# A change to a kernel

A Trainium2 kernel in raw Bass. Each change is traced through the code before it is run; then its result is given, and at the end why.

## The inputs

From the reference program:

~~~python
kernel_name = 'mk_sandwich_d1_jaxref_r4_1a8b54'
~~~

The reference program's inputs, by name, type and shape:

~~~text
L0_attn_x: float32 [16, 1024, 256]
L0_attn_w_in: float32 [256, 1024]
L0_attn_conv_w: float32 [512, 1, 4]
L0_attn_conv_b: float32 [512]
L0_attn_w_xproj: float32 [512, 32]
L0_attn_w_dt: float32 [512, 512]
L0_attn_b_dt: float32 [512]
L0_attn_A_log: float32 [512, 16]
L0_attn_D: float32 [512]
L0_attn_w_out: float32 [512, 256]
L0_attn_ln_g: float32 [256]
L0_attn_ln_b: float32 [256]
L0_ffn_Win: float32 [256, 64]
L0_ffn_bin_: float32 [64]
L0_ffn_W1: float32 [64, 16]
L0_ffn_b1: float32 [64, 16]
L0_ffn_W2: float32 [64, 16]
L0_ffn_b2: float32 [64]
L0_ffn_Wout: float32 [64, 256]
L0_ffn_bout: float32 [256]
~~~

## The kernel

This version passes the check below. Parts that the changes do not touch are left out, as marked.

~~~python
from contextlib import ExitStack
import concourse.bass as bass
from concourse import mybir
F32 = mybir.dt.float32
ALU = mybir.AluOpType
ACT = mybir.ActivationFunctionType
P = 128
B, L, DM = 16, 1024, 256
DI, NS, TAPS = 512, 16, 4
KM, KD = DM // P, DI // P
TT, TC = 256, 512
SUB = TT // P
TILES = B * L // TT
HALF = 8
SLOTS = HALF * KD
M, INNER = 64, 16
HH = INNER // 2
EPS = 1e-5
EXP_CAP = 2.0 ** 60
RING = 8
PAIR = 2
ROWS = 4
DT_AT = (0, 1, 4, 5, 6, 7, 8, 9, 10, 11, 11, 12, 12, 13, 14, 14)
BC_AT = (2, 2, 3, 3)
XH_AT = (15, 15, 16, 16, 18, 19, 20, 21)
CONV_AT = (20, 20, 21, 22, 22, 23, 23, 24, 24, 25, 26, 26, 27, 28, 28, 29)
Z_AT = (25, 27, 29, 30)
PROJ_AT = (15, 16, 17, 17, 18, 18, 19, 19)
LAG_B, LAG_SCAN, LAG_POST, LAG_FFN, LAG_STORE = 1, 3, 5, 6, 7
def at(slots, s):
    return [j for j, slot in enumerate(slots) if slot == s]
def bass_mamba_mlp_sandwich(nc, x, w_in, conv_w, conv_b, w_xproj, w_dt, b_dt, A_log, D, w_out,
                            ln_g, ln_b, Win, bin_, W1, b1, W2, b2, Wout, bout, out):
    with ExitStack() as ctx:
        def sb(name, *shape):
            return ctx.enter_context(nc.sbuf_tensor(name, list(shape), F32))
        def sem(name):
            return ctx.enter_context(nc.semaphore(name))
        b_rows = nc.dram_tensor("b_rows", [TILES, NS, TT], F32).ap()
        gates = nc.dram_tensor("gates", [TILES, P, SUB * DI], F32).ap()
        w_in_sb = sb("w_in_sb", P, KM, 2 * DI)
        w_dt_sb = sb("w_dt_sb", P, KD, DI)
        w_x_sb = sb("w_x_sb", P, KD, 2 * NS)
# ... lines 44 to 51 left out
        d_sb = sb("d_sb", P, KD)
        g_sb = sb("g_sb", P, KM)
        beta_sb = sb("beta_sb", P, KM)
        win_sb = sb("win_sb", P, KM, 2 * M)
        bin_sb = sb("bin_sb", P, 1)
        w1_sb = sb("w1_sb", P, HH)
        b1_sb = sb("b1_sb", P, HH)
        b1f = sb("b1f", P, HH)
        w2_sb = sb("w2_sb", P, HH)
        w2_diag = sb("w2_diag", P, HH, M)
        b2_sb = sb("b2_sb", M, 1)
        wout_sb = sb("wout_sb", M + 1, DM)
# ... lines 64 to 72 left out
        xn = sb("xn", P, SUB, DM)
        xnT = sb("xnT", P, KM, TT)
        xraw = sb("xraw", P, KD, TAPS - 1 + TT)
        tails = sb("tails", P, 5, KD, TAPS - 1)
# ... lines 77 to 100 left out
        x1 = sb("x1", P, 2, SUB, DM)
        x1_stats = sb("x1_stats", P, SUB, 6)
        x1_mv = sb("x1_mv", P, SUB, 2)
        x1_std = sb("x1_std", P, 2, SUB)
        x1n = sb("x1n", P, SUB, DM)
        x1nT = sb("x1nT", P, KM, TT)
        hid = sb("hid", P, 2, TT)
        gT = sb("gT", M + 1, TT)
        f_stats = sb("f_stats", P, SUB, 6)
        f_mv = sb("f_mv", P, SUB, 2)
        f_std = sb("f_std", P, 2, SUB)
        f_shift = sb("f_shift", P, SUB)
        fo = sb("fo", P, SUB, DM)
        x2 = sb("x2", P, SUB, DM)
        def bank(name):
            return ctx.enter_context(nc.psum_tensor(name, [P, 512], F32))
        hT_bank = [bank("hT0"), bank("hT1")]
        lo_bank, hi_bank = bank("lo_bank"), bank("hi_bank")
        mix0, mix1 = bank("mix0"), bank("mix1")
        post_bank, ffn_bank = bank("post_bank"), bank("ffn_bank")
        weights_in = sem("weights_in")
        waits_taken = sem("waits_taken")
# ... lines 123 to 185 left out
        x1_step = sem("x1_step")
        x1_rstd = sem("x1_rstd")
        x1n_ready = sem("x1n_ready")
        x1T_done = sem("x1T_done")
        x1nT_ready = sem("x1nT_ready")
        s_done = sem("s_done")
        hid_ready = sem("hid_ready")
        hid_used = sem("hid_used")
        gT_ready = sem("gT_ready")
        f_done = sem("f_done")
        f_step = sem("f_step")
        f_rstd = sem("f_rstd")
        f_shifted = sem("f_shifted")
        fo_ready = sem("fo_ready")
        x2_ready = sem("x2_ready")
        out_stored = sem("out_stored")
        def wait(eng, s, value):
            if not isinstance(value, int) or value > 0:
                eng.wait_ge(s, value)
        def take_waits(pool):
            pool.sem_inc(waits_taken, 1)
# ... lines 207 to 212 left out
        def over_iterations(eng, body):
            for lo, hi in zip(edges, edges[1:]):
                stages = {
                    "next_x": lo + 1 < TILES,
                    "prep_a": 0 <= lo < TILES,
                    "prep_b": LAG_B <= lo < TILES + LAG_B,
                    "scan": LAG_SCAN <= lo < TILES + LAG_SCAN,
                    "before": LAG_SCAN < lo < TILES + LAG_SCAN,
                    "drain": lo == TILES + LAG_SCAN,
                    "post": LAG_POST <= lo < TILES + LAG_POST,
                    "ffn": LAG_FFN <= lo < TILES + LAG_FFN,
                    "store": LAG_STORE <= lo,
                }
# ... lines 226 to 230 left out
        def adds(s, stages, i, before):
            return (stages["scan"] and (i > 0 or stages["before"])) or (stages["drain"] and i == 0)
# ... lines 233 to 299 left out
        def _(pool):
# ... lines 301 to 314 left out
            def body(it, st):
                tile_x, tile_a, tile_b, half = it + 1, it, it - LAG_B, it - LAG_SCAN
                tile_p, tile_f, tile_o = it - LAG_POST, it - LAG_FFN, it - LAG_STORE
                for s in range(SLOTS):
                    i, d = s // KD, s % KD
                    if st["store"] and s == 3:
                        pool.wait_ge(fo_ready, tile_o + 1)
                        wait(pool, out_stored, 16 * tile_o)
                        take_waits(pool)
                        pool.tensor_tensor(x2[:, :, :], x1[:, tile_o % 2, :, :], fo[:, :, :], ALU.add).then_inc(x2_ready, 1)
                    if st["next_x"] and s == 12:
                        pool.wait_ge(x_step, tile_x + 1)
                        v = x_norm[:, tile_x % 8, 2:6]
# ... lines 328 to 333 left out
                        pool.tensor_copy(xraw[:, :, 0:TAPS - 1], tails[:, tile_a % 4, :, :]).then_inc(head_ready, 1)
                    if st["prep_a"] and s == 27:
                        pool.wait_ge(xraw_ready, 2 * tile_a + 2)
                        pool.wait_ge(head_ready, tile_a + 1)
                        take_waits(pool)
                        pool.tensor_copy(tails[:, tile_a % 4 + 1, :, :], xraw[:, :, TT:TT + TAPS - 1]).then_inc(tail_saved, 1)
                    if st["prep_b"] and s in (18, 23):
                        q = (s == 23)
                        pool.wait_ge(dt_ready, 2 * tile_b + 1 + q)
                        pool.wait_ge(xb_ready, tile_b + 1)
                        if q == 0:
                            if st["scan"]:
                                wait(pool, inp_ready, (tile_b - 2) // 2 * (2 * SLOTS))
                        t0 = (tile_b % 2) * TT
                        take_waits(pool)
                        pool.tensor_tensor(u_sb[:, tile_b // 2 % 2, 2 * q:2 * q + 2, bass.ds(t0, TT)],
                                           dt_sb[:, tile_b // 2 % 2, 2 * q:2 * q + 2, bass.ds(t0, TT)],
                                           xb[:, 2 * q:2 * q + 2, :], ALU.mult).then_inc(u_ready, 1)
                    if st["post"] and s == 10:
                        pool.wait_ge(gate_in, 16 * tile_p + 16)
                        pool.wait_ge(acc_done, ((tile_p // 2) * NS + NS - 1) * 4 + (tile_p % 2) * SUB + SUB)
                        wait(pool, ygT_done, 2 * tile_p)
                        take_waits(pool)
                        pool.tensor_tensor(yg[:, :, :], acc[:, bass.ds((tile_p % 4) * SUB, SUB), :],
                                           gate_r[:, :, :], ALU.mult).then_inc(yg_ready, 1)
                    if st["post"] and s == 26:
                        pool.wait_ge(r_step, 2 * tile_p + 2)
                        pool.tensor_tensor(r_std[:, 1, :], r_std[:, 0, :], minus_half[:, 0:SUB], ALU.pow).then_inc(r_rstd, 1)
                    if st["post"] and s == 28:
                        pool.wait_ge(rn_ready, tile_p + 1)
                        pool.wait_ge(xr_in, 16 * tile_p + 16)
                        wait(pool, x2_ready, tile_p - 1)
                        take_waits(pool)
                        pool.tensor_tensor(x1[:, tile_p % 2, :, :], xr[:, :, :], rn[:, :, :], ALU.add).then_inc(x1_ready, 1)
                    if st["post"] and s == 31:
                        pool.wait_ge(x1_step, tile_p + 1)
                        pool.tensor_tensor(x1_std[:, 1, :], x1_std[:, 0, :], minus_half[:, 0:SUB], ALU.pow).then_inc(x1_rstd, 1)
                    if st["ffn"] and s == 21:
                        pool.wait_ge(f_step, tile_f + 1)
                        pool.tensor_tensor(f_std[:, 1, :], f_std[:, 0, :], minus_half[:, 0:SUB], ALU.pow).then_inc(f_rstd, 1)
                    if st["scan"]:
# ... lines 375 to 387 left out
        def _(act):
# ... lines 389 to 391 left out
            def body(it, st):
                tile_x, tile_a, tile_b, half = it + 1, it, it - LAG_B, it - LAG_SCAN
                tile_p, tile_f, tile_o = it - LAG_POST, it - LAG_FFN, it - LAG_STORE
                for s in range(SLOTS):
                    i, d = s // KD, s % KD
                    if st["scan"]:
# ... lines 398 to 403 left out
                        else:
                            wait(act, state_saved, half * HALF + i + 1 - NS)
                            act.activation(inp[:, pair, 1, 0:1], state[:, chunk % 2, (half * HALF + i) % NS, d:d + 1],
                                           ACT.Copy).then_inc(first_ready, 1)
                        act.activation(decay[:, pair, s % PAIR, 1:], dt_sb[:, chunk % 2, d, :], ACT.Exp,
                                       scale=a_neg[:, (half * HALF + i) % NS, d:d + 1]).then_inc(decay_ready, 1)
                    if st["prep_b"] and s in (14, 19):
                        q = (s == 19)
                        act.wait_ge(dt_mm, 2 * tile_b + 1 + q)
                        wait(act, dt_ready, 2 * tile_b + q)
                        bnk = (lo_bank, hi_bank)[q]
                        for k in range(2):
                            a = act.activation(e_sb[:, k, :], bnk[:, k * TT:(k + 1) * TT], ACT.Exp,
                                               bias=b_dt_sb[:, 2 * q + k:2 * q + k + 1])
                        a.then_inc(e_ready, 1)
                    if st["prep_b"] and s in (16, 21):
                        q = (s == 21)
                        act.wait_ge(e_capped, 2 * tile_b + 1 + q)
                        act.activation(e_sb[:, :, :], e_sb[:, :, :], ACT.Ln, bias=1.0).then_inc(l_ready, 1)
                    if st["prep_b"] and s == 7:
                        act.wait_ge(xb_ready, tile_b + 1)
                        wait(act, xbDT_done, 2 * tile_b)
                        for k in range(KD):
                            a = act.activation(xbD[:, k, :], xb[:, k, :], ACT.Copy, scale=d_sb[:, k:k + 1])
                        a.then_inc(xbD_ready, 1)
                    if st["prep_b"] and s in (13, 15):
                        q = (s == 13)
                        act.wait_ge(xbDT_done, 2 * tile_b + 2 - q)
                        if st["scan"]:
                            wait(act, yg_ready, tile_b - 3)
                        act.activation(acc[:, bass.ds((tile_b % 4) * SUB + q, 1), :].rearrange("p o d -> p (o d)"),
                                       (mix0, mix1)[q][:, :], ACT.Copy).then_inc(acc_init, 1)
                    if st["next_x"] and s == 17:
                        act.wait_ge(x_shifted, tile_x + 1)
                        wait(act, xT_done, tile_x)
                        for q in range(SUB):
                            a = act.activation(xn[:, q, :], xt[:, q, :], ACT.Identity,
                                               scale=x_norm[:, tile_x % 8, 4 + q:5 + q], bias=x_shift[:, q:q + 1])
                        a.then_inc(xn_ready, 1)
                    if st["prep_a"] and s == 12:
                        act.wait_ge(xT_done, tile_a + 1)
                        wait(act, z_done, tile_a)
                        for k in range(KM):
                            a = act.activation(xnT[:, k, :], mix0[:, k * TT:(k + 1) * TT], ACT.Identity,
                                               scale=g_sb[:, k:k + 1], bias=beta_sb[:, k:k + 1])
                        a.then_inc(xnT_ready, 1)
                    if st["prep_a"] and s in (21, 26):
                        q = (s == 26)
                        act.wait_ge(xh_done, 2 * tile_a + 1 + q)
                        wait(act, conv_done, tile_a)
                        wait(act, tail_saved, tile_a)
                        act.activation(xraw[:, 2 * q:2 * q + 2, TAPS - 1:],
                                       (mix1, mix0)[q][:, :].rearrange("p (k t) -> p k t", k=2), ACT.Copy)\
                           .then_inc(xraw_ready, 1)
                    if st["prep_b"] and s == 2:
                        act.preload_act_table_set("silu_and_others")
                        act.wait_ge(conv_done, tile_b + 1)
                        wait(act, u_ready, 2 * tile_b)
                        wait(act, xbD_ready, tile_b)
                        wait(act, dt_mm, 2 * tile_b)
                        for k in range(KD):
# ... lines 465 to 467 left out
                        act.wait_ge(z_done, tile_b + 1)
                        wait(act, gate_stored, 16 * tile_b)
                        for q in range(SUB):
                            a = act.activation(gate_w[:, q, :], (mix1, mix0)[q][:, :], ACT.Silu)
                        a.then_inc(gate_ready, 1)
                        act.preload_act_table_set("natural_log_exp_and_others")
                    if st["ffn"] and s == 2:
                        act.wait_ge(x1T_done, tile_f + 1)
                        act.activation(x1nT[:, :, :], post_bank[:, :].rearrange("p (k t) -> p k t", k=KM),
                                       ACT.Copy).then_inc(x1nT_ready, 1)
                    if st["prep_b"] and s == 8:
                        act.wait_ge(bc_done, tile_b + 1)
                        wait(act, b_stored, 16 * tile_b)
                        wait(act, cT_done, tile_b)
                        act.activation(bc_rows[:, :], mix0[0:2 * NS, 0:TT], ACT.Copy).then_inc(bc_rows_ready, 1)
                    if st["prep_b"] and s == 10:
                        act.wait_ge(cT_done, tile_b + 1)
                        if st["scan"]:
                            wait(act, acc_done, (tile_b - 4) // 2 * (NS * 4))
                        act.activation(c_tok[:, bass.ds((tile_b // 2 % 3) * NS, NS), bass.ds((tile_b % 2) * SUB, SUB)]
                                       .rearrange("p n s -> p s n"),
                                       mix0[:, 0:SUB * 2 * NS].rearrange("p (s n) -> p s n", s=SUB)[:, :, NS:2 * NS],
                                       ACT.Copy).then_inc(c_ready, 1)
                    if st["post"] and s in (16, 18):
                        q = (s == 18)
                        act.wait_ge(ygT_done, 2 * tile_p + 1 + q)
                        wait(act, proj_done, tile_p)
                        act.activation(ygT[:, q, :, :], post_bank[:, :].rearrange("p (k t) -> p k t", k=KD),
                                       ACT.Copy).then_inc(ygT_ready, 1)
                    if st["post"] and s == 23:
                        act.wait_ge(xr_in, 16 * tile_p + 16)
                        wait(act, r_step, 2 * tile_p - 1)
                        for q in range(SUB):
                            a = act.activation(xm[:, q, :], xr[:, q, :], ACT.Identity, bias=x_norm[:, tile_p % 8, q:q + 1])
                        a.then_inc(xm_ready, 1)
                    if st["post"] and s == 28:
                        act.wait_ge(r_shifted, tile_p + 1)
                        wait(act, x1_ready, tile_p)
                        for q in range(SUB):
                            a = act.activation(rn[:, q, :], r_sb[:, q, :], ACT.Identity, scale=r_std[:, 1, q:q + 1],
                                               bias=r_shift[:, q:q + 1])
                        a.then_inc(rn_ready, 1)
                    if st["ffn"] and 6 <= s < 6 + HH:
                        k = s - 6
                        if k == 0:
                            act.wait_ge(s_done, tile_f + 1)
                        wait(act, hid_used, HH * tile_f + max(k - 1, 0))
                        act.activation(hid[:, k % 2, :], post_bank[:, 0:TT], ACT.Relu, scale=w1_sb[:, k:k + 1],
                                       bias=b1f[:, k:k + 1]).then_inc(hid_ready, 1)
                    if st["ffn"] and s == 15:
                        act.wait_ge(hid_used, HH * tile_f + HH)
                        wait(act, f_done, tile_f)
                        act.activation(gT[0:M, :], ffn_bank[0:M, 0:TT], ACT.Identity, bias=b2_sb[:, :]).then_inc(gT_ready, 1)
                    if st["ffn"] and s == 25:
                        act.wait_ge(f_shifted, tile_f + 1)
                        wait(act, x2_ready, tile_f)
                        for q in range(SUB):
                            a = act.activation(fo[:, q, :], ffn_bank[:, q * DM:(q + 1) * DM], ACT.Identity,
                                               scale=f_std[:, 1, q:q + 1], bias=f_shift[:, q:q + 1])
                        a.then_inc(fo_ready, 1)
            over_iterations(act, body)
        @block.tensor
        def _(pe):
# ... lines 531 to 533 left out
            def transpose_to(out_ap, in_ap):
                return pe.transpose(out_ap, in_ap, ident[:, :])
            def body(it, st):
                tile_x, tile_a, tile_b, half = it + 1, it, it - LAG_B, it - LAG_SCAN
                tile_p, tile_f, tile_o = it - LAG_POST, it - LAG_FFN, it - LAG_STORE
                for s in range(SLOTS):
                    i, d = s // KD, s % KD
                    if adds(s, st, i, None):
# ... lines 542 to 550 left out
                        t.then_inc(hT_done, 1)
                    if st["prep_b"]:
                        for j in at(DT_AT, s):
                            k, c = j // KD, j % KD
# ... lines 555 to 558 left out
                            if k % 2 and c == KD - 1:
                                m.then_inc(dt_mm, 1)
                    if st["prep_b"] and s in (8, 10):
                        q = (s == 8)
                        if q:
# ... lines 564 to 579 left out
                    if st["prep_a"]:
                        for j in at(XH_AT, s):
                            k, c = j // KM, j % KM
                            if j == 0:
                                pe.wait_ge(xnT_ready, tile_a + 1)
                            if j % KD == 0:
                                wait(pe, acc_init, 2 * tile_a - 1 + k // 2)
                            m = pe.matmul((mix1, mix0)[k // 2][:, k % 2 * TT:k % 2 * TT + TT],
                                          w_in_sb[:, c, k * P:(k + 1) * P], xnT[:, c, :], start=(c == 0), stop=(c == KM - 1))
                            if k % 2 and c == KM - 1:
                                m.then_inc(xh_done, 1)
                        for j in at(CONV_AT, s):
# ... lines 592 to 601 left out
                        for j in at(Z_AT, s):
                            q, c = j // KM, j % KM
                            if c == 0:
                                pe.wait_ge(xraw_ready, 2 * tile_a + 1 + q)
                            m = pe.matmul((mix1, mix0)[q][:, :], xnT[:, c, q * P:(q + 1) * P], w_in_sb[:, c, DI:2 * DI],
                                          start=(c == 0), stop=(c == KM - 1))
                            if j == len(Z_AT) - 1:
                                m.then_inc(z_done, 1)
                    if st["prep_b"]:
                        for c in at(BC_AT, s):
                            if c == 0:
                                pe.wait_ge(gate_ready, tile_b + 1)
                            m = pe.matmul(mix0[0:2 * NS, 0:TT], w_x_sb[:, c, :], xb[:, c, :], start=(c == 0), stop=(c == KD - 1))
                            if c == KD - 1:
                                m.then_inc(bc_done, 1)
                    if st["prep_b"] and s == 5:
                        pe.wait_ge(bc_rows_ready, tile_b + 1)
                        pe.sem_inc(pe_waits_taken, 1)
                        for q in range(SUB):
                            t = pe.transpose(mix0[:, q * 2 * NS:(q + 1) * 2 * NS], bc_rows[:, q * P:(q + 1) * P],
                                             ident[0:2 * NS, 0:2 * NS])
                        t.then_inc(cT_done, 1)
                    if st["post"] and s in (11, 13):
                        q = (s == 13)
                        if q == 0:
                            pe.wait_ge(yg_ready, tile_p + 1)
                            wait(pe, hid_ready, HH * tile_p)
                        else:
                            pe.wait_ge(ygT_ready, 2 * tile_p + 1)
                        for k in range(KD):
                            t = transpose_to(post_bank[:, k * P:(k + 1) * P], yg[:, q, k * P:(k + 1) * P])
                        t.then_inc(ygT_done, 1)
                    if st["post"]:
                        for j in at(PROJ_AT, s):
                            q, c = j // KD, j % KD
                            if j == 0:
                                pe.wait_ge(ygT_ready, 2 * tile_p + 2)
                            m = pe.matmul(post_bank[:, q * DM:(q + 1) * DM], ygT[:, q, c, :], w_out_sb[:, c, :],
                                          start=(c == 0), stop=(c == KD - 1))
                            if j == len(PROJ_AT) - 1:
                                m.then_inc(proj_done, 1)
                    if st["post"] and s == 30:
                        pe.wait_ge(x1n_ready, tile_p + 1)
                        pe.wait_ge(r_step, 2 * tile_p + 1)
                        for k in range(KM):
                            for q in range(SUB):
                                t = transpose_to(post_bank[:, k * TT + q * P:k * TT + (q + 1) * P], x1n[:, q, k * P:(k + 1) * P])
                        t.then_inc(x1T_done, 1)
                    if st["ffn"] and s in (1, 2):
                        c = s - 1
                        if c == 0:
                            pe.wait_ge(x1nT_ready, tile_f + 1)
                        m = pe.matmul(post_bank[:, 0:TT], win_sb[:, c, :], x1nT[:, c, :], start=(c == 0), stop=(c == KM - 1))
                        if c == KM - 1:
                            m.then_inc(s_done, 1)
                    if st["ffn"] and 3 <= s < 3 + HH:
                        k = s - 3
                        pe.wait_ge(hid_ready, HH * tile_f + k + 1)
                        if k == 0:
                            wait(pe, fo_ready, tile_f)
                        pe.matmul(ffn_bank[0:M, 0:TT], w2_diag[:, k, :], hid[:, k % 2, :], start=(k == 0),
                                  stop=(k == HH - 1)).then_inc(hid_used, 1)
                    if st["ffn"] and s in (13, 14):
                        q = s - 13
                        if q == 0:
                            pe.wait_ge(gT_ready, tile_f + 1)
                        m = pe.matmul(ffn_bank[:, q * DM:(q + 1) * DM], gT[:, q * P:(q + 1) * P], wout_sb[:, :],
                                      start=True, stop=True)
                        if q:
                            m.then_inc(f_done, 1)
            over_iterations(pe, body)
        @block.vector
        def _(dve):
# ... lines 675 to 678 left out
            for k in range(KD):
                for c in range(TAPS):
                    dve.tensor_scalar(conv_diag[:, k, c, :], ident[:, :], conv_w_sb[:, k, c:c + 1], None, ALU.mult)
            for k in range(HH):
                dve.tensor_scalar(w2_diag[:, k, :], ident2[:, :], w2_sb[:, k:k + 1], None, ALU.mult)
            dve.memset(gT[M:M + 1, :], 1.0)
            dve.scalar_tensor_tensor(b1f[:, :], w1_sb[:, :], bin_sb[:, 0:1], b1_sb[:, :], ALU.mult, ALU.add)\
               .then_inc(const_dve, 1)
            def body(it, st):
                tile_x, tile_a, tile_b, half = it + 1, it, it - LAG_B, it - LAG_SCAN
                tile_p, tile_f, tile_o = it - LAG_POST, it - LAG_FFN, it - LAG_STORE
                for s in range(SLOTS):
                    i, d = s // KD, s % KD
                    if st["next_x"] and s == 5:
                        dve.wait_ge(x_in, 16 * tile_x + 16)
                        for q in range(SUB):
                            o = dve.bn_stats(x_stats[:, q, :], xt[:, q, :])
                        o.then_inc(x_stats_done, 1)
                    if st["ffn"] and s == 16:
                        dve.wait_ge(f_done, tile_f + 1)
                        for q in range(SUB):
                            o = dve.bn_stats(f_stats[:, q, :], ffn_bank[:, q * DM:(q + 1) * DM])
                        o.then_inc(f_stats_done, 1)
                    if st["post"] and s == 21:
                        dve.wait_ge(r_step, 2 * tile_p + 1)
                        for q in range(SUB):
                            o = dve.bn_stats(r_stats[:, q, :], r_sb[:, q, :])
                        o.then_inc(r_stats_done, 1)
                    if st["post"] and s == 26:
                        dve.wait_ge(x1_ready, tile_p + 1)
                        for q in range(SUB):
# ... lines 710 to 723 left out
                            pair = s // PAIR % (RING // PAIR)
                            dve.tensor_tensor_scan(h[:, hb, d:d + PAIR, :].rearrange("p k t -> p (k t)")[:, 1:],
                                                   decay[:, pair, :, :].rearrange("p k t -> p (k t)")[:, 1:],
                                                   inp[:, pair, :, :].rearrange("p k t -> p (k t)")[:, 1:],
                                                   state[:, chunk % 2, (half * HALF + i) % NS, d:d + 1],
                                                   ALU.mult, ALU.add).then_inc(scan_done, PAIR)
                    if st["next_x"] and s == 5:
                        dve.wait_ge(x_stats_done, tile_x + 1)
                        dve.sem_inc(dve_waits_taken, 1)
                        for q in range(SUB):
                            o = dve.bn_aggr(x_mv[:, q, :], x_stats[:, q, :])
                        o.then_inc(x_mv_done, 1)
                    if st["ffn"] and s == 16:
                        dve.wait_ge(f_stats_done, tile_f + 1)
                        dve.sem_inc(dve_waits_taken, 1)
                        for q in range(SUB):
                            o = dve.bn_aggr(f_mv[:, q, :], f_stats[:, q, :])
                        o.then_inc(f_mv_done, 1)
                    if st["post"] and s == 21:
                        dve.wait_ge(r_stats_done, tile_p + 1)
                        dve.sem_inc(dve_waits_taken, 1)
                        for q in range(SUB):
                            o = dve.bn_aggr(r_mv[:, q, :], r_stats[:, q, :])
                        o.then_inc(r_mv_done, 1)
                    if st["post"] and s == 26:
                        dve.wait_ge(x1_stats_done, tile_p + 1)
                        dve.sem_inc(dve_waits_taken, 1)
# ... lines 751 to 761 left out
                        y = acc[:, bass.ds((step // NS % 2) * 4 + da, 1), :].rearrange("p o d -> p (o d)")
                        dve.scalar_tensor_tensor(y, hT_bank[da % 2][:, :], c_tok[:, step % (3 * NS), da:da + 1], y,
                                                 ALU.mult, ALU.add).then_inc(acc_done, 1)
                    if st["scan"] and d == KD - 1:
                        dve.wait_ge(scan_done, half * SLOTS + s + 1)
                        dve.tensor_scalar(state[:, 1, (half * HALF + i) % NS, :], h[:, hb, :, TC], 1.0, None, ALU.mult).then_inc(state_saved, 1)
                    if st["next_x"] and s == 5:
                        dve.wait_ge(x_mv_done, tile_x + 1)
                        slot8 = tile_x % 8
                        dve.tensor_scalar(x_norm[:, slot8, 0:2], x_mv[:, :, 0], -1.0, None, ALU.mult)
                        dve.tensor_scalar(x_norm[:, slot8, 2:4], x_mv[:, :, 1], EPS, None, ALU.add)
                        dve.tensor_scalar(x_norm[:, slot8, 4:6], x_mv[:, :, 1], 1.0 + EPS, EPS * EPS, ALU.mult, ALU.add)\
                           .then_inc(x_step, 1)
                    if st["next_x"] and s == 9:
                        dve.wait_ge(x_rstd, tile_x + 1)
                        wait(dve, xn_ready, tile_x)
                        dve.tensor_tensor(x_shift[:, :], x_norm[:, tile_x % 8, 0:2], x_norm[:, tile_x % 8, 4:6], ALU.mult)\
                           .then_inc(x_shifted, 1)
                    if st["prep_b"] and s in (11, 16):
                        q = (s == 16)
                        dve.wait_ge(e_ready, 2 * tile_b + 1 + q)
                        dve.tensor_scalar(e_sb[:, :, :], e_sb[:, :, :], EXP_CAP, None, ALU.min).then_inc(e_capped, 1)
                    if st["prep_b"] and s in (13, 18):
                        q = (s == 18)
                        dve.wait_ge(l_ready, 2 * tile_b + 1 + q)
# ... lines 787 to 790 left out
                        for k in range(2):
                            o = dve.scalar_tensor_tensor(
                                dt_sb[:, tile_b // 2 % 2, 2 * q + k, bass.ds((tile_b % 2) * TT, TT)],
                                bnk[:, k * TT:(k + 1) * TT], b_dt_sb[:, 2 * q + k:2 * q + k + 1], e_sb[:, k, :],
                                ALU.add, ALU.max)
                        o.then_inc(dt_ready, 1)
                    if st["post"] and s == 20:
                        dve.wait_ge(xm_ready, tile_p + 1)
                        dve.wait_ge(proj_done, tile_p + 1)
                        wait(dve, rn_ready, tile_p)
                        for q in range(SUB):
                            o = dve.scalar_tensor_tensor(r_sb[:, q, :], xm[:, q, :], x_norm[:, tile_p % 8, 2 + q:3 + q],
                                                         post_bank[:, q * DM:(q + 1) * DM], ALU.mult, ALU.add)
                        o.then_inc(r_step, 1)
                    if st["post"] and s == 21:
                        dve.wait_ge(r_mv_done, tile_p + 1)
                        dve.tensor_scalar(r_std[:, 0, :], r_mv[:, :, 1], EPS, None, ALU.add).then_inc(r_step, 1)
                    if st["post"] and s == 23:
                        dve.wait_ge(r_rstd, tile_p + 1)
                        wait(dve, rn_ready, tile_p)
                        dve.scalar_tensor_tensor(r_shift[:, :], r_mv[:, :, 0], -1.0, r_std[:, 1, :], ALU.mult, ALU.mult)\
                           .then_inc(r_shifted, 1)
                    if st["post"] and s == 26:
                        dve.wait_ge(x1_mv_done, tile_p + 1)
                        dve.tensor_scalar(x1_std[:, 0, :], x1_mv[:, :, 1], EPS, None, ALU.add).then_inc(x1_step, 1)
                    if st["post"] and s == 28:
                        dve.wait_ge(x1_rstd, tile_p + 1)
                        wait(dve, x1T_done, tile_p)
# ... lines 819 to 821 left out
                        o.then_inc(x1n_ready, 1)
                    if st["ffn"] and s == 16:
                        dve.wait_ge(f_mv_done, tile_f + 1)
                        dve.tensor_scalar(f_std[:, 0, :], f_mv[:, :, 1], EPS, None, ALU.add).then_inc(f_step, 1)
                    if st["ffn"] and s == 19:
                        dve.wait_ge(f_rstd, tile_f + 1)
                        wait(dve, fo_ready, tile_f)
                        dve.scalar_tensor_tensor(f_shift[:, :], f_mv[:, :, 0], -1.0, f_std[:, 1, :], ALU.mult, ALU.mult)\
                           .then_inc(f_shifted, 1)
            over_iterations(dve, body)
N_WEIGHTS = 24
_INS = ["x", "w_in", "conv_w", "conv_b", "w_xproj", "w_dt", "b_dt", "A_log", "D", "w_out", "ln_g", "ln_b"]
_FFN = ["Win", "bin_", "W1", "b1", "W2", "b2", "Wout", "bout"]
def kernel(**inputs):
# ... lines 836 to 841 left out
    for name in ["L0_attn_" + n for n in _INS] + ["L0_ffn_" + n for n in _FFN]:
        a = _np.ascontiguousarray(inputs[name])
        arrays[f"in_{name}_dram"] = a
        args.append(nc.dram_tensor(f"in_{name}_dram", a.shape, _mybir.dt.from_np(a.dtype), kind="ExternalInput").ap())
    shape = inputs["L0_attn_x"].shape
    args.append(nc.dram_tensor("out_0_dram", shape, _mybir.dt.float32, kind="ExternalOutput").ap())
# ... lines 848 to 851 left out
~~~

## The check

Each version is built for the chip and then run in the instruction-level simulator with its race detector on. The run must end, and the outputs must be finite and agree with the reference within bounds. A version can fail by a data race, a semaphore race, a deadlock, NaN or inf, wrong values, a read of memory that it has not written, or a refusal by the build. The simulator fills memory that was never written with NaN and refuses most reads of bytes that still belong to an earlier tile.

## Change 1, to the kernel above

~~~diff
--- before.py
+++ after.py
@@ -22,10 +22,10 @@
 ROWS = 4
 DT_AT = (0, 1, 4, 5, 6, 7, 8, 9, 10, 11, 11, 12, 12, 13, 14, 14)
 BC_AT = (2, 2, 3, 3)
-XH_AT = (15, 15, 16, 16, 18, 19, 20, 21)
+XH_AT = (15, 16, 16, 17, 18, 19, 20, 21)
 CONV_AT = (20, 20, 21, 22, 22, 23, 23, 24, 24, 25, 26, 26, 27, 28, 28, 29)
 Z_AT = (25, 27, 29, 30)
-PROJ_AT = (15, 16, 17, 17, 18, 18, 19, 19)
+PROJ_AT = (13, 14, 15, 15, 16, 17, 17, 18)
 LAG_B, LAG_SCAN, LAG_POST, LAG_FFN, LAG_STORE = 1, 3, 5, 6, 7
 def at(slots, s):
     return [j for j, slot in enumerate(slots) if slot == s]
@@ -104,6 +104,7 @@
         x1_std = sb("x1_std", P, 2, SUB)
         x1n = sb("x1n", P, SUB, DM)
         x1nT = sb("x1nT", P, KM, TT)
+        s_sb = sb("s_sb", P, TT)
         hid = sb("hid", P, 2, TT)
         gT = sb("gT", M + 1, TT)
         f_stats = sb("f_stats", P, SUB, 6)
@@ -189,6 +190,7 @@
         x1T_done = sem("x1T_done")
         x1nT_ready = sem("x1nT_ready")
         s_done = sem("s_done")
+        s_ready = sem("s_ready")
         hid_ready = sem("hid_ready")
         hid_used = sem("hid_used")
         gT_ready = sem("gT_ready")
@@ -337,8 +339,8 @@
                         pool.wait_ge(head_ready, tile_a + 1)
                         take_waits(pool)
                         pool.tensor_copy(tails[:, tile_a % 4 + 1, :, :], xraw[:, :, TT:TT + TAPS - 1]).then_inc(tail_saved, 1)
-                    if st["prep_b"] and s in (18, 23):
-                        q = (s == 23)
+                    if st["prep_b"] and s in (20, 25):
+                        q = (s == 25)
                         pool.wait_ge(dt_ready, 2 * tile_b + 1 + q)
                         pool.wait_ge(xb_ready, tile_b + 1)
                         if q == 0:
@@ -416,8 +418,8 @@
                             a = act.activation(e_sb[:, k, :], bnk[:, k * TT:(k + 1) * TT], ACT.Exp,
                                                bias=b_dt_sb[:, 2 * q + k:2 * q + k + 1])
                         a.then_inc(e_ready, 1)
-                    if st["prep_b"] and s in (16, 21):
-                        q = (s == 21)
+                    if st["prep_b"] and s in (17, 22):
+                        q = (s == 22)
                         act.wait_ge(e_capped, 2 * tile_b + 1 + q)
                         act.activation(e_sb[:, :, :], e_sb[:, :, :], ACT.Ln, bias=1.0).then_inc(l_ready, 1)
                     if st["prep_b"] and s == 7:
@@ -455,7 +457,7 @@
                         act.activation(xraw[:, 2 * q:2 * q + 2, TAPS - 1:],
                                        (mix1, mix0)[q][:, :].rearrange("p (k t) -> p k t", k=2), ACT.Copy)\
                            .then_inc(xraw_ready, 1)
-                    if st["prep_b"] and s == 2:
+                    if st["prep_b"] and s == 5:
                         act.preload_act_table_set("silu_and_others")
                         act.wait_ge(conv_done, tile_b + 1)
                         wait(act, u_ready, 2 * tile_b)
@@ -471,7 +473,7 @@
                             a = act.activation(gate_w[:, q, :], (mix1, mix0)[q][:, :], ACT.Silu)
                         a.then_inc(gate_ready, 1)
                         act.preload_act_table_set("natural_log_exp_and_others")
-                    if st["ffn"] and s == 2:
+                    if st["ffn"] and s == 5:
                         act.wait_ge(x1T_done, tile_f + 1)
                         act.activation(x1nT[:, :, :], post_bank[:, :].rearrange("p (k t) -> p k t", k=KM),
                                        ACT.Copy).then_inc(x1nT_ready, 1)
@@ -488,13 +490,13 @@
                                        .rearrange("p n s -> p s n"),
                                        mix0[:, 0:SUB * 2 * NS].rearrange("p (s n) -> p s n", s=SUB)[:, :, NS:2 * NS],
                                        ACT.Copy).then_inc(c_ready, 1)
-                    if st["post"] and s in (16, 18):
-                        q = (s == 18)
+                    if st["post"] and s in (14, 16):
+                        q = (s == 16)
                         act.wait_ge(ygT_done, 2 * tile_p + 1 + q)
                         wait(act, proj_done, tile_p)
                         act.activation(ygT[:, q, :, :], post_bank[:, :].rearrange("p (k t) -> p k t", k=KD),
                                        ACT.Copy).then_inc(ygT_ready, 1)
-                    if st["post"] and s == 23:
+                    if st["post"] and s == 22:
                         act.wait_ge(xr_in, 16 * tile_p + 16)
                         wait(act, r_step, 2 * tile_p - 1)
                         for q in range(SUB):
@@ -511,8 +513,10 @@
                         k = s - 6
                         if k == 0:
                             act.wait_ge(s_done, tile_f + 1)
+                            act.activation(s_sb[:, :], post_bank[:, 0:TT], ACT.Copy).then_inc(s_ready, 1)
+                            act.wait_ge(s_ready, tile_f + 1)
                         wait(act, hid_used, HH * tile_f + max(k - 1, 0))
-                        act.activation(hid[:, k % 2, :], post_bank[:, 0:TT], ACT.Relu, scale=w1_sb[:, k:k + 1],
+                        act.activation(hid[:, k % 2, :], s_sb[:, :], ACT.Relu, scale=w1_sb[:, k:k + 1],
                                        bias=b1f[:, k:k + 1]).then_inc(hid_ready, 1)
                     if st["ffn"] and s == 15:
                         act.wait_ge(hid_used, HH * tile_f + HH)
@@ -621,11 +625,11 @@
                             t = pe.transpose(mix0[:, q * 2 * NS:(q + 1) * 2 * NS], bc_rows[:, q * P:(q + 1) * P],
                                              ident[0:2 * NS, 0:2 * NS])
                         t.then_inc(cT_done, 1)
-                    if st["post"] and s in (11, 13):
-                        q = (s == 13)
+                    if st["post"] and s in (9, 11):
+                        q = (s == 11)
                         if q == 0:
                             pe.wait_ge(yg_ready, tile_p + 1)
-                            wait(pe, hid_ready, HH * tile_p)
+                            wait(pe, s_ready, tile_p)
                         else:
                             pe.wait_ge(ygT_ready, 2 * tile_p + 1)
                         for k in range(KD):
@@ -661,8 +665,8 @@
                             wait(pe, fo_ready, tile_f)
                         pe.matmul(ffn_bank[0:M, 0:TT], w2_diag[:, k, :], hid[:, k % 2, :], start=(k == 0),
                                   stop=(k == HH - 1)).then_inc(hid_used, 1)
-                    if st["ffn"] and s in (13, 14):
-                        q = s - 13
+                    if st["ffn"] and s in (12, 13):
+                        q = s - 12
                         if q == 0:
                             pe.wait_ge(gT_ready, tile_f + 1)
                         m = pe.matmul(ffn_bank[:, q * DM:(q + 1) * DM], gT[:, q * P:(q + 1) * P], wout_sb[:, :],
@@ -689,7 +693,7 @@
                 tile_p, tile_f, tile_o = it - LAG_POST, it - LAG_FFN, it - LAG_STORE
                 for s in range(SLOTS):
                     i, d = s // KD, s % KD
-                    if st["next_x"] and s == 5:
+                    if st["next_x"] and s == 6:
                         dve.wait_ge(x_in, 16 * tile_x + 16)
                         for q in range(SUB):
                             o = dve.bn_stats(x_stats[:, q, :], xt[:, q, :])
@@ -699,7 +703,7 @@
                         for q in range(SUB):
                             o = dve.bn_stats(f_stats[:, q, :], ffn_bank[:, q * DM:(q + 1) * DM])
                         o.then_inc(f_stats_done, 1)
-                    if st["post"] and s == 21:
+                    if st["post"] and s == 20:
                         dve.wait_ge(r_step, 2 * tile_p + 1)
                         for q in range(SUB):
                             o = dve.bn_stats(r_stats[:, q, :], r_sb[:, q, :])
@@ -727,7 +731,7 @@
                                                    inp[:, pair, :, :].rearrange("p k t -> p (k t)")[:, 1:],
                                                    state[:, chunk % 2, (half * HALF + i) % NS, d:d + 1],
                                                    ALU.mult, ALU.add).then_inc(scan_done, PAIR)
-                    if st["next_x"] and s == 5:
+                    if st["next_x"] and s == 6:
                         dve.wait_ge(x_stats_done, tile_x + 1)
                         dve.sem_inc(dve_waits_taken, 1)
                         for q in range(SUB):
@@ -739,7 +743,7 @@
                         for q in range(SUB):
                             o = dve.bn_aggr(f_mv[:, q, :], f_stats[:, q, :])
                         o.then_inc(f_mv_done, 1)
-                    if st["post"] and s == 21:
+                    if st["post"] and s == 20:
                         dve.wait_ge(r_stats_done, tile_p + 1)
                         dve.sem_inc(dve_waits_taken, 1)
                         for q in range(SUB):
@@ -765,7 +769,7 @@
                     if st["scan"] and d == KD - 1:
                         dve.wait_ge(scan_done, half * SLOTS + s + 1)
                         dve.tensor_scalar(state[:, 1, (half * HALF + i) % NS, :], h[:, hb, :, TC], 1.0, None, ALU.mult).then_inc(state_saved, 1)
-                    if st["next_x"] and s == 5:
+                    if st["next_x"] and s == 6:
                         dve.wait_ge(x_mv_done, tile_x + 1)
                         slot8 = tile_x % 8
                         dve.tensor_scalar(x_norm[:, slot8, 0:2], x_mv[:, :, 0], -1.0, None, ALU.mult)
@@ -794,7 +798,7 @@
                                 bnk[:, k * TT:(k + 1) * TT], b_dt_sb[:, 2 * q + k:2 * q + k + 1], e_sb[:, k, :],
                                 ALU.add, ALU.max)
                         o.then_inc(dt_ready, 1)
-                    if st["post"] and s == 20:
+                    if st["post"] and s == 19:
                         dve.wait_ge(xm_ready, tile_p + 1)
                         dve.wait_ge(proj_done, tile_p + 1)
                         wait(dve, rn_ready, tile_p)
@@ -802,10 +806,10 @@
                             o = dve.scalar_tensor_tensor(r_sb[:, q, :], xm[:, q, :], x_norm[:, tile_p % 8, 2 + q:3 + q],
                                                          post_bank[:, q * DM:(q + 1) * DM], ALU.mult, ALU.add)
                         o.then_inc(r_step, 1)
-                    if st["post"] and s == 21:
+                    if st["post"] and s == 20:
                         dve.wait_ge(r_mv_done, tile_p + 1)
                         dve.tensor_scalar(r_std[:, 0, :], r_mv[:, :, 1], EPS, None, ALU.add).then_inc(r_step, 1)
-                    if st["post"] and s == 23:
+                    if st["post"] and s == 22:
                         dve.wait_ge(r_rstd, tile_p + 1)
                         wait(dve, rn_ready, tile_p)
                         dve.scalar_tensor_tensor(r_shift[:, :], r_mv[:, :, 0], -1.0, r_std[:, 1, :], ALU.mult, ALU.mult)\
~~~

### Trace

**Step 1. Hunks in order.**
- `XH_AT` becomes (15,16,16,17,18,19,20,21) and `PROJ_AT` (13,14,15,15,16,17,17,18): PE slots for mix1/mix0 and post_bank.
- New `s_sb` [128,256] F32, 1024 bytes per partition. New semaphore `s_ready`.
- Pool `u_sb` writes: slots 18/23 to 20/25.
- ACT: Ln 16/21 to 17/22; silu block 2 to 5; `x1nT` copy 2 to 5; `ygT` 16/18 to 14/16; `xm` 23 to 22.
- ACT at FFN k=0: copies post_bank to `s_sb`; the Relus read `s_sb`.
- PE: `yg` transposes 11/13 to 9/11, guarded by `s_ready` instead of `hid_ready`; output FFN matmuls 13/14 to 12/13.
- DVE: x statistics 5 to 6; r_sb 20 to 19; r statistics 21 to 20; `r_shift` 23 to 22.

**Step 2. The new buffer.** Writer: `act.activation(s_sb[:, :], post_bank[:, 0:TT], ACT.Copy)` after `s_done >= tile_f+1`. Shapes are [128,256] on both sides. ScalarE may read PSUM, and the output is SBUF. The first Relu follows `act.wait_ge(s_ready, tile_f + 1)`, so the read after write on one engine has its completion wait. Can the next tile's copy overwrite `s_sb` under an old Relu? ACT at slot 15 waits `hid_used >= 8*tile_f+8`; PE's eighth matmul waited for `hid_ready >= 8*tile_f+8`, so all eight Relus had finished. Closed.

Only ACT increments `s_ready`, once per FFN tile. Values are 1 for tile 0, 31 for tile 30 and 64 for tile 63, one meaning each.

**Step 3. post_bank under the weaker guard.** PE slot 9 overwrites the bank with `yg` transposes. It now has `wait(pe, s_ready, tile_p)`. At iteration 6, tile_p=1 and tile_f=0: value 1 is this iteration's `s_sb` copy. At iteration 36, tile_p=31, tile_f=30: value 31, again the current one. At iteration 5 tile_p=0, no FFN ran, and no wait is needed. At 68, tile_p=63 and the copy of tile 62 gives 63. No Relu reads the bank any more, so the dropped `hid_ready` wait protected nothing else there.

Besides ACT's `ygT` copies, taken in step 4, the remaining readers are DVE's `r_sb`, covered by PE slot 30's `r_step >= 2*tile_p+1`, and ACT's `x1nT`, covered by PE slot 1's `x1nT_ready`. A conflict of engines on this bank does not arise there.

**Step 4. ygT and projection.** ACT slot 14 waits `ygT_done 2p+1` (PE slot 9); PE slot 11 waits `ygT_ready 2p+1`; ACT slot 16 waits `ygT_done 2p+2`; PE slot 13 (`j == 0`) waits `ygT_ready 2p+2`. The projection overwrites the bank only after both reads. `PROJ_AT` still has eight entries, and j=7 increments `proj_done` at 18. DVE slot 19 waits for that count. Rewriting `ygT` waits `proj_done >= tile_p`. Ordered.

**Step 5. Does the silu move deadlock the iteration's start?** PE at slots 1 and 2 waits for `x1nT_ready` and `gate_ready`, now produced at ACT slot 5; the DT matmuls at PE slot 0 need `xb`, also from that block (their wait is in left-out lines). In the blocks of slot 5 ACT needs `conv_done`, `z_done`, `x1T_done`, `u_ready 2*tile_b`, `dt_mm 2*tile_b`, `xbD_ready tile_b` and `gate_stored 16*tile_b`, all from the previous iteration. Its decay ring holds 8 slots, so slots 4 and 5 need scans of the previous slots 28 and 29. DVE finished those, since slot 31 of the previous iteration waits `scan_done` through itself. The `state_saved` value lies NS states back. Hence ACT reaches slot 5 without PE's current slots.

Next, PE s=2 gives `s_done`, ACT s=6 uses it; PE s=3 needs `hid_ready` from ACT s=6; PE s=5 needs `bc_rows_ready` from ACT s=8, placed ahead of hid k=2, which itself needs only PE k=0. ACT s=7 reads `xb` after slot 5 wrote it. No cycle.

**Step 6. Cycle through PE slots 9 to 13?** PE 9 waits Pool 10. Pool 10 needs `acc_done`: for even tile_p=2c at iteration 2c+5 these are the first two accumulations of the current slots 0 to 3, needing PE's early adds only. For odd tiles they are older. Pool's ring needs scans around 0 to 3.

PE 11 waits ACT 14. ACT 12 waits `xT_done`, whose PE slot is left out. mix0 bounds it: ACT 12 reads mix0 before ACT 15 reads the `xbD` transpose written there at PE 10, so `xT` must precede that write. ACT 13 needs `xbDT_done` from PE 8 and `hid_used` k=5, also PE 8. ACT 14's exponential needs `dt_mm` from DT index 7 at PE 9, before the transposes. PE 12 waits `gT_ready` at ACT 15, which needs the eighth hid matmul at PE 10. PE 13 waits ACT 16, which needs PE 11 and scans 8 and 9. Those need DVE 9, waiting for Pool 12, which waits for the statistics now at DVE 6. Each runs forward.

**Step 7. Softplus chain.** DVE 11 caps after ACT 14; ACT 17 Ln waits DVE 11; DVE 13 waits ACT 17; ACT 19 waits `dt_ready 2b+1` from DVE 13; DVE 16 waits ACT 19; ACT 22 Ln waits DVE 16; DVE 18 waits ACT 22. ACT 21 in between needs `xh_done`, j=3 now at PE 17, whose adds can depend on accumulation near DVE 15. Not on DVE 18. ACT needs scans 14 and 15 by slot 22. Pool 20 needs DVE 13 and Pool 25 needs DVE 18. Closed.

**Step 8. XH and u.** XH j=0 waits `xnT_ready` and `acc_init`; j=4, still at 18, waits the second one. Same order, same start/stop pairs. `u_sb` of chunk c is first multiplied at the next iteration, on Pool itself; `xb` is not rewritten before `u_ready 2*tile_b`. No overlap.

**Step 9. Post statistics.** DVE 19 writes `r_sb` after `xm_ready` (ACT 22, behind Ln, which needs only DVE 16) and `proj_done`. Slot 20 then waits `r_step 2p+1`, the statistics and the aggregate, giving 2p+2. Pool 26 takes that; DVE 22 waits `r_rstd`. Pool up to 25 needs `dt_ready` from DVE 18 and scans near 17, all before DVE 22. ACT 28 waits `r_shifted`. `xm` is rewritten after `r_step 2p-1`. Fine.

**Step 10. Tables, space, hidden code.** `silu_and_others` is loaded and `natural_log_exp_and_others` restored inside slot 5, so no Exp lands between; Copy and Relu are filler in every set, per the Trainium skill on ScalarE tables. The space total cannot be formed; growth is 1 KiB. The DMA queue code and body lines 555-558, 564-579 and 711-723 are left out. Totals of the `*_waits_taken` increments are unchanged.

**Step 11. Weighing.** No fault was found. The riskiest new access is the slot 9 overwrite of post_bank, closed by `wait(pe, s_ready, tile_p)` together with the `s_sb` copy that increments it. The remaining risk is a cycle through left-out waits or the SBUF limit. The forecast is a pass.

Verdict before the run: it passes the check (chance of passing: 85 in 100).

### Result

The version passed the check.

## Why change 1 passed

A near version failed with a data race:

~~~text
PsumBankConflict: PSUM bank conflict (core 0): PE WRITE(ffn_bank) and the earlier Activation READ(ffn_bank) both use PSUM bank 7, partitions 0-31, and nothing orders them: the earlier instruction is Activation instruction #314 and engine PE is only synchronized with Activation instructions through #307.
Prior Instruction I-2391 : ACT Activation out=[dt.float32@hid_set+256:[[512, 128], [1, 256]]] in=[dt.float32@ffn_bank_set+256:[[512, 128], [1, 256]], dt.float32@b1f_set+1:[[8, 128], [1, 1]], dt.float32@w1_sb_set+1:[[8, 128], [1, 1]], 0] func=ActivationFunctionType.Relu  update:S[hid_ready]++1
[cut]
~~~

From that version to this one (the hunks that bear on the fault; one other is left out):

~~~diff
--- before.py
+++ after.py
@@ -105,4 +105,5 @@
         x1n = sb("x1n", P, SUB, DM)
         x1nT = sb("x1nT", P, KM, TT)
+        s_sb = sb("s_sb", P, TT)
         hid = sb("hid", P, 2, TT)
         gT = sb("gT", M + 1, TT)
@@ -512,6 +514,8 @@
                         if k == 0:
                             act.wait_ge(s_done, tile_f + 1)
+                            act.activation(s_sb[:, :], post_bank[:, 0:TT], ACT.Copy).then_inc(s_ready, 1)
+                            act.wait_ge(s_ready, tile_f + 1)
                         wait(act, hid_used, HH * tile_f + max(k - 1, 0))
-                        act.activation(hid[:, k % 2, :], ffn_bank[:, TT:], ACT.Relu, scale=w1_sb[:, k:k + 1],
+                        act.activation(hid[:, k % 2, :], s_sb[:, :], ACT.Relu, scale=w1_sb[:, k:k + 1],
                                        bias=b1f[:, k:k + 1]).then_inc(hid_ready, 1)
                     if st["ffn"] and s == 15:
@@ -626,5 +630,5 @@
                         if q == 0:
                             pe.wait_ge(yg_ready, tile_p + 1)
-                            wait(pe, x1nT_ready, tile_p)
+                            wait(pe, s_ready, tile_p)
                         else:
                             pe.wait_ge(ygT_ready, 2 * tile_p + 1)
@@ -652,6 +656,5 @@
                         if c == 0:
                             pe.wait_ge(x1nT_ready, tile_f + 1)
-                            wait(pe, fo_ready, tile_f)
-                        m = pe.matmul(ffn_bank[:, TT:], win_sb[:, c, :], x1nT[:, c, :], start=(c == 0), stop=(c == KM - 1))
+                        m = pe.matmul(post_bank[:, 0:TT], win_sb[:, c, :], x1nT[:, c, :], start=(c == 0), stop=(c == KM - 1))
                         if c == KM - 1:
                             m.then_inc(s_done, 1)
@@ -659,4 +662,6 @@
                         k = s - 3
                         pe.wait_ge(hid_ready, HH * tile_f + k + 1)
+                        if k == 0:
+                            wait(pe, fo_ready, tile_f)
                         pe.matmul(ffn_bank[0:M, 0:TT], w2_diag[:, k, :], hid[:, k % 2, :], start=(k == 0),
                                   stop=(k == HH - 1)).then_inc(hid_used, 1)
~~~

The easiest place to break is the source of the eight Relus. PE writes `ffn_bank[0:M, 0:TT]` after only `hid_ready >= HH * tile_f + k + 1`, so matmul k can run beside Relu k+1. The Trainium skill on PSUM and the checker's message state the same deciding rule: TensorE writes and ScalarE reads in one bank and quadrant need an order, even at different columns.

The near version kept the Relu input in `ffn_bank[:, TT:]`. Its message names an unordered PE write and a Relu reading at element 256, with output `hid_set+256` and bias `b1f_set+1`. That is Relu k=1, since `hid_ready` covers only Relu k=0 when matmul k=0 starts. PE's instruction is not in the printed part; matmul k=0 is the likely one.

Here the Relus read `s_sb[:, :]` in SBUF. Matmul k touches `ffn_bank` only, and the one remaining PSUM read of that input is the copy from `post_bank`. The copy follows `s_done`. PE slot 9 overwrites `post_bank` only after `wait(pe, s_ready, tile_p)`, which counts that copy's completion. `act.wait_ge(s_ready, tile_f + 1)` orders the copy before the Relus. On `ffn_bank`, `wait(pe, fo_ready, tile_f)` at k=0 holds off the next tile until the previous output is read.

On a chip. No chip run of this version is shown, and a pass in the simulator leaves that open.

The trace in hindsight. The forecast was right. Steps 2 and 3 decided it: `s_sb` feeds the Relus, and `s_ready` guards the slot 9 overwrite of `post_bank`. One link in step 6 is false: scans 8 and 9 are one instruction in the body of DVE slot 8, which stands before slot 9's `x_rstd` wait, so scans 8 and 9 do not wait for Pool 12. The link only added a dependency that is not there, so the finding of no cycle is not harmed. The counts hold on recount, among them the copy of tile 30 giving `s_ready` 31, the eighth hidden matmul at PE slot 10, and `XH_AT` index 3 at slot 17. The trace never checked `ffn_bank`, where the near version failed; `gT_ready` and `fo_ready` close it. Steps 5, 6 and 8 leaned on left-out waits (`xb`, the ring, the `xT` slot, the Pool multiply). The simulator pass settles the open doubts about a cycle and the space limit for the simulated build only.

To carry over. When a matmul's result is read several times by ScalarE while TensorE already writes the products of those reads, check that the two never share a PSUM bank and quadrant, or copy the source to SBUF once and let the bank's next writer wait for that copy.
